# A change to a kernel

A Trainium2 kernel in raw Bass. Each change is traced through the code before it is run; then its result is given, and at the end why.

## The inputs

From the reference program:

~~~python
kernel_name = 'mk_adaln_ffn_d1_seqx_r4_c4f3bc'
~~~

The reference program's inputs, by name, type and shape:

~~~text
x: float32 [8, 256, 512]
cond_2048: float32 [8, 512]
L0_cond_W_ih: float32 [512, 1536]
L0_cond_W_hh: float32 [512, 1536]
L0_cond_b_ih: float32 [1536]
L0_cond_b_hh: float32 [1536]
L0_ffn_w_gate: float32 [512, 8]
L0_ffn_w_gate_up: float32 [8, 512, 512]
L0_ffn_w_down: float32 [8, 256, 512]
L0_ffn_w_sh_gate_up: float32 [512, 2048]
L0_ffn_w_sh_down: float32 [1024, 512]
~~~

## The kernel

This version passes the check below. Parts that the changes do not touch are left out, as marked.

~~~python
from contextlib import ExitStack
import numpy as np
import concourse.bass as bass
from concourse import mybir
ALU = mybir.AluOpType
ACT = mybir.ActivationFunctionType
AX = mybir.AxisListType
F32 = mybir.dt.float32
F16 = mybir.dt.float16
U32 = mybir.dt.uint32
U8 = mybir.dt.uint8
P = 128
B, T, D = 8, 256, 512
KC = 4
E = 8
TB = 32
NBLK = T // TB
N = TB * B
SUB = 16
CH = 2048
NCHUNK = 24
A_SH = 2.0 ** -64
# ... lines 23 to 33 stand in the diff
    def __init__(self, nc, ctx):
        self.nc, self.ctx = nc, ctx
        self.q = {k: [] for k in ("pe", "dve", "act", "sp")}
        self.count = {}
        self.sems = {}
    def sem(self, name):
        self.sems[name] = self.ctx.enter_context(self.nc.semaphore(name))
        self.count[name] = 0
        return name
    def op(self, eng, fn, waits=(), post=None, by=1):
        if post is not None:
            self.count[post] += by
        self.q[eng].append((tuple(w for w in waits if w is not None), fn, post, by))
        return (post, self.count[post]) if post is not None else None
    def play(self, eng, e):
        met = {}
        for waits, fn, post, by in self.q[eng]:
            need = {}
            for s, v in waits:
# ... lines 53 to 60 left out
def adaln_ffn(nc, x, h0, wih, whh, bih, bhh, wr, wgu, wd, ident, iota, y):
    with ExitStack() as ctx:
        f = Flow(nc, ctx)
        def psum(name):
            return ctx.enter_context(nc.psum_tensor(name, [P, 512], F32))
        arena = ctx.enter_context(nc.sbuf_tensor("arena", [P, 212800], U8))
        gi_d = nc.dram_tensor("gi_scratch", [NBLK, P, 12, N], F32)
        def view(off, n, dt):
            size = 2 if dt == F16 else 4
            return arena[:, off:off + n * size].bitcast(dt)
        psG = psum("psG")
        psM = psum("psM")
        psU = [psum("psU0"), psum("psU1")]
# ... lines 74 to 99 stand in the diff
        iot = view(c0 + 896, 8, F32)
# ... lines 101 to 120 stand in the diff
            f.sem(f"st_gi{k}")
        def ld(out, in_, post, *waits):
            return f.op("sp", lambda e: e.dma_start(out, in_), waits, post, 16)
        def pv(fn, *waits):
            return f.op("dve", fn, waits, "prep_v")
        def pa(fn, *waits):
# ... lines 127 to 148 stand in the diff
            return pa(lambda e: e.activation(in_, in_, ACT.Abs, accum_out=out), *waits)
        def spread(k0, nk, *dep):
            v = f.op("pe", lambda e: e.matmul(psM[0:nk, 0:128], gcol[:, k0:k0 + nk], idf[:, :], start=True, stop=True),
                     (*dep, v_a), "prep_p")
            v = pv(lambda e: e.tensor_reduce(mx[0:nk, 40:41], psM[0:nk, 0:128], AX.X, ALU.max), v)
            v = f.op("pe", lambda e: e.matmul(psM[:, 0:nk], mx[0:nk, 40:41].broadcast_to([nk, 128]), idf[0:nk, 0:nk],
                                              start=True, stop=True), (v,), "prep_p")
            return pv(lambda e: e.tensor_scalar(sc[:, k0:k0 + nk], psM[:, 0:nk], 2.0 ** -40, None, ALU.max), v)
        def floors(k0, nk, v):
            bits = sc[:, k0:k0 + nk].bitcast(U32)
            v = pv(lambda e: e.tensor_scalar(bits, bits, 0x7F800000, None, ALU.bitwise_and), v)
            v = pv(lambda e: e.reciprocal(sc[:, 8 + k0:8 + k0 + nk], sc[:, k0:k0 + nk]), v)
            return pv(lambda e: e.tensor_scalar(sc[:, 8 + k0:8 + k0 + nk], sc[:, 8 + k0:8 + k0 + nk],
                                                2.0 ** 14, None, ALU.mult), v)
# ... lines 163 to 241 stand in the diff
            def ready(self):
# ... lines 243 to 255 stand in the diff
                yield None
            for fc in range(12):
                n = 12 * p + fc
                ps = gi_ps[n % 6][:, 0:N]
                while n >= 6 and n - 6 not in v_ev:
# ... lines 261 to 283 stand in the diff
                    yield None
# ... lines 285 to 294 stand in the diff
            p = (s * SUB * B) // N
# ... lines 296 to 319 stand in the diff
                v = pv(lambda e: e.tensor_reduce(mx[0:1, 40:41], psM[0:1, 0:128], AX.X, ALU.max), got["p"])
                got["p"] = f.op("pe", lambda e: e.matmul(psM[:, 0:1], mx[0:1, 40:41].broadcast_to([1, 128]), idf[0:1, 0:1],
                                                         start=True, stop=True), (v,), "prep_p")
            def s3():
# ... lines 324 to 365 stand in the diff
            for c in range(KC):
# ... lines 367 to 416 stand in the diff
        v_x_free = [None] * 3
        v_ah_free = [None] * 3
        v_cb_free = [None]
        v_cmb_free = [None]
        v_d_free = [None] * 4
        turn = [0]
        current_nt = [N]
# ... lines 424 to 427 left out
        def fa(fn, *w):
            return f.op("act", fn, w, "ffn_a")
        def ffn(b, v_h):
# ... lines 431 to 434 left out
            def mm_(out, l_ap, r_ap, st, sp_, waits, post):
                return f.op("pe", lambda e: e.matmul(out, l_ap, r_ap, start=st, stop=sp_), waits,
                            "ffn_p" if post else None)
            for tc in range(ntc):
                for c in range(KC):
                    for i, (ph, pw) in enumerate(PROD):
                        st, sp_ = (c == 0 and i == 0), (c == KC - 1 and i == 2)
# ... lines 442 to 452 left out
            def router_1():
# ... lines 454 to 456 left out
                for k, o in enumerate(TC):
                    a = fa(lambda e, k=k, o=o: e.activation(pr[:, o], lg[:, o], ACT.Exp, bias=sm[:, k:k + 1],
                                                            scale=col(C_IR), accum_out=sm[:, 2 + k:3 + k]), v)
# ... lines 460 to 488 left out
            done = {}
            def unit_cb(i):
                e_ = i // 2
                for tc in range(ntc):
                    for s in range(2):
                        l_ap = cmb[:, tc, s, e_:e_ + 1].broadcast_to([P, 128])
                        last = tc == ntc - 1 and s == 1
# ... lines 496 to 501 left out
            def unit_gu(n_, i):
# ... lines 503 to 510 left out
                for gu, (e_, o) in enumerate(cols):
                    while e_ not in v_gs:
                        yield None
                    for c in range(KC):
                        for j, (ph, pw) in enumerate(PROD):
                            st, sp_ = (c == 0 and j == 0), (c == KC - 1 and j == 2)
                            w_ap = half(W_GU + e_ * 4 + c, pw)[:, o:o + 128]
                            r = mm_(psU[k][:, 256 * gu:256 * gu + nt], w_ap, hh[:, ph, c, 0:nt], st, sp_,
                                    (v_h, v_u_free[k], v_gs[e_], *v_gi_read) if st else (), sp_ and gu == 1)
                            yield nt / 2.4 + 2.5
                return r
            def elementwise(n_, i, r):
                k, x_ = turn[0] % 2, turn[0] % 3
                turn[0] += 1
                t_, a_ = X[x_][:, 0:nt], AH[x_][:, :, 0:nt]
# ... lines 526 to 533 stand in the diff
                        act_now.remove(gate)
                    v = fv(lambda e: e.scalar_tensor_tensor(out=t_, in0=t_, scalar=1.0, in1=g,
                                                            op0=ALU.add, op1=ALU.mult), got["a"])
                    if late_dve:
                        late_dve.pop(0)()
                    al = A_RT if i < 16 else A_SH
# ... lines 540 to 548 left out
                def low():
                    v = fv(lambda e: e.tensor_tensor(a_[:, 1], t_, a_[:, 0], ALU.subtract), got["hi"])
# ... lines 551 to 554 left out
            def unit_down(n_, i):
# ... lines 556 to 559 left out
                for hc in range(4):
                    for j, (pa_, pw) in enumerate(PROD):
                        st, sp_ = (n_ == 0 and j == 0), (n_ == 23 and j == 2)
                        w_ap = half(W_D + d_, pw)[:, hc * 128:hc * 128 + 128]
# ... lines 564 to 579 left out
            for n_, i in enumerate(order):
# ... lines 581 to 587 left out
                if i < 16:
                    if i % 2 == 0:
                        while "v" not in route or (n_ - 1 not in done and not late_ok(n_ - 1)):
                            yield None
                        yield from unit_cb(i)
                    elementwise(n_, i, r)
            yield from unit_down(22, order[22])
            yield from unit_down(23, order[23])
            while finished[0] != b:
# ... lines 597 to 603 stand in the diff
                    budget -= 1700 if current_nt[0] == N else 1000
            elif late_dve:
                late_dve.pop(0)()
                budget -= 500
            for q in splits:
                while q.ready() and budget > 0:
                    q.follow()
                    budget -= 680
            splits[:] = [q for q in splits if not q.over()]
            while work and budget > 0:
                c, fn = work.pop(0)
                fn()
                budget -= c
                if fn.__name__ in ("s1", "s2"):
# ... lines 618 to 624 stand in the diff
        def fill(budget):
            while budget > 0:
                if current[0] is None:
                    if not blocks:
                        return
                    current[0] = blocks.pop(0)
                    begun.add(len(begun) - NBLK + 1)
                c = next(current[0], "end")
                if c == "end":
                    current[0] = None
                    continue
                if c is None:
# ... lines 637 to 656 stand in the diff
                fill(2700.0)
                while act_now:
# ... lines 659 to 670 stand in the diff
        while blocks or current[0] is not None or work or ew or late_dve or splits:
            fill(2700.0)
            while act_now:
                act_now.pop(0)()
            do_work(2500.0)
        block = ctx.enter_context(nc.Block())
        @block.sync
        def _(e):
            f.play("sp", e)
            for s in ("st_y", *(f"st_gi{k}" for k in range(NEV))):
                e.wait_ge(f.sems[s], f.count[s])
        @block.tensor
        def _(e):
            f.play("pe", e)
        @block.vector
        def _(e):
            f.play("dve", e)
        @block.scalar
        def _(e):
            f.play("act", e)
def kernel(x, cond_2048, L0_cond_W_ih, L0_cond_W_hh, L0_cond_b_ih, L0_cond_b_hh, L0_ffn_w_gate,
           L0_ffn_w_gate_up, L0_ffn_w_down, L0_ffn_w_sh_gate_up, L0_ffn_w_sh_down):
    import concourse.bacc as _bacc
    from concourse.bass_utils import run_bass_kernel_spmd as _run
    c = np.ascontiguousarray
    def rows(w):
        k, m = w.shape
        return np.asarray(w).reshape(k // 128, 128, m).transpose(1, 0, 2)
# ... lines 699 to 708 stand in the diff
                                axis=1).reshape(128, 24576)),
        "wd": c(np.concatenate([rows(L0_ffn_w_sh_down), rows(np.asarray(L0_ffn_w_down).reshape(2048, 512))],
                               axis=1).reshape(128, 12288)),
        "ident": np.eye(128, dtype=np.float32),
        "iota": c(np.broadcast_to(np.arange(8, dtype=np.float32), (128, 8))),
    }
# ... lines 715 to 720 left out
    got = r.results[0]["y"]
    return c(got.reshape(128, 8, 4, 32, 8).transpose(4, 1, 3, 2, 0).reshape(8, 256, 512))
~~~

## The check

Each version is built for the chip and then run in the instruction-level simulator with its race detector on. The run must end, and the outputs must be finite and agree with the reference within bounds. A version can fail by a data race, a semaphore race, a deadlock, NaN or inf, wrong values, a read of memory that it has not written, or a refusal by the build. The simulator fills memory that was never written with NaN and refuses most reads of bytes that still belong to an earlier tile.

## Change 1, to the kernel above

~~~diff
--- before.py
+++ after.py
@@ -23,11 +23,13 @@
 A_RT = 2.0 ** -74
 CB = 1024.0
 QUOTA = 4300.0
-WINDOW_0 = 3000.0
-WINDOW = 2000.0
-PRE_MAX = 8
 QUOTA_F = 3150.0
 CATCH_UP = 3600.0
+WINDOW_0 = 2300.0
+WINDOW = 2000.0
+WINDOW_A = 2600.0
+EARLY = 9
+GU_MAX = (0, 2, 4, 6, 8, 10, 12)
 NEV = 4
 BLOCKS = [(32 * k, 32) for k in range(7)] + [(224, 16), (240, 16)]
 class Flow:
@@ -74,26 +76,32 @@
         psD = [psum(f"psD{i}") for i in range(4)]
         SHIFT = 2
         W_HH, W_GU, W_D = 0, 12, 60
-        W_IH = 60 + SHIFT
-        XP = [W_IH + 12 + SHIFT + 4 * k for k in range(2)]
-        EV = XP[1] + 4
-        XALL = W_GU + SHIFT + 32
+        W_IH = 72
+        X_MAX = W_GU + SHIFT + 16
+        D_MAX = W_GU + SHIFT + 32
         U0 = 87 * CH
         def raw(slot, n):
             return view(slot * CH, n * 512, F32)
         def half(slot, part):
             return view(slot * CH + part * 1024, 512, F16)
+        gi_2 = view(U0 + 8192, 3072, F32).rearrange("p (s f n) -> p s f n", s=2, f=12)
         hb = [view(U0 + 4096 * k, 2048, F16).rearrange("p (s c n) -> p s c n", s=2, c=KC) for k in range(2)]
         gi = [view(U0 + 8192 + 6144 * k, 1536, F32).rearrange("p (f n) -> p f n", f=12) for k in range(2)]
         xy = view(U0 + 20480, 1024, F32).rearrange("p (c n) -> p c n", c=KC)
+        xp_raw = U0 + 20480
+        XS = [U0 + 4096, U0 + 24576]
+        ev = [view(o, 256, F32) for o in (71 * CH, 71 * CH + 1024, 86 * CH, 86 * CH + 1024)]
         X = [view(o, 256, F32) for o in (U0 + 24576, U0 + 25600, 86 * CH)]
         AH = [view(o, 512, F16).rearrange("p (s n) -> p s n", s=2) for o in (U0 + 26624, U0 + 27648, 86 * CH + 1024)]
         g0 = U0 + 28672
-        Tt = view(g0, 384, F32).rearrange("p (f m) -> p f m", f=12)
-        g0 += 1536
-        Hs, zh, mm, qq, ww, nn, zc, nc1 = [view(g0 + 128 * k, 32, F32) for k in range(8)]
-        g0 += 1024
-        c0 = U0 + 31232
+        Tt = view(g0, 576, F32).rearrange("p (f m) -> p f m", f=12)
+        g0 += 2304
+        Hs, zh, qq, zc, nc1 = [view(g0 + 128 * k, 32, F32) for k in range(5)]
+        h0f = qq
+        g0 += 640
+        Uv = view(g0, 96, F32)
+        g0 += 384
+        c0 = g0
         idf = view(c0, 128, F32)
         idh = view(c0 + 512, 128, F16)
         sc = view(c0 + 768, 32, F32)
@@ -101,20 +109,18 @@
         bi = view(c0 + 928, 12, F32)
         bh = view(c0 + 976, 12, F32)
         bs = view(c0 + 1024, 12, F32)
-        bhn = view(c0 + 1072, 32, F32)
-        wr_raw = view(c0 + 1200, 32, F32)
-        wr_h = view(c0 + 1328, 64, F16).rearrange("p (s n) -> p s n", s=2)
-        h0f = view(c0 + 1456, 32, F32)
-        hst = [view(c0 + 1584 + 128 * k, 64, F16).rearrange("p (c s n) -> p c s n", s=2, c=KC) for k in range(2)]
-        mx = view(c0 + 1840, 64, F32)
-        gcol = view(c0 + 2096, 16, F32)
-        rt = view(c0 + 2160, 128, F32)
-        cmb = view(c0 + 2672, 32, F16).rearrange("p (t s e) -> p t s e", t=2, s=2)
-        idx = view(c0 + 2736, 16, U32)
-        Uv = view(c0 + 2800, 96, F32)
-        assert c0 + 3184 <= 212800 and g0 <= c0
-        for n_ in ("ld_a", "ld_x0", "ld_x1", "ld_x2", "ld_x3", "ld_ih0", "ld_ih1", "ld_hh0", "ld_hh1", "ld_gu0", "ld_gu1", "ld_gu2", "ld_gu3", "ld_d0", "ld_d1", "ld_d2", "ld_d3", "ld_gi0",
-                   "ld_gi1", "ld_xy", "ld_xp0", "ld_xp1", "st_y", "prep_v", "prep_a", "prep_p", "gi_p", "gi_a",
+        wr_h = view(c0 + 1072, 64, F16).rearrange("p (s n) -> p s n", s=2)
+        hst = [view(c0 + 1200 + 256 * k, 128, F16).rearrange("p (c q n) -> p c q n", q=4, c=KC) for k in range(2)]
+        mx = view(c0 + 1712, 48, F32)
+        gcol = view(c0 + 1904, 16, F32)
+        rt = view(c0 + 1968, 128, F32)
+        wr_raw = rt[:, 0:32]
+        cmb = view(c0 + 2480, 32, F16).rearrange("p (t s e) -> p t s e", t=2, s=2)
+        idx = view(c0 + 2544, 16, U32)
+        assert c0 + 2608 <= 212800
+        for n_ in ("ld_a", "ld_x0", "ld_x1", "ld_ih0", "ld_ih1", "ld_hh0", "ld_hh1", "ld_e0", "ld_e1", "ld_l0", "ld_l1",
+                   *(f"ld_gu{q}" for q in range(6)), *(f"ld_d{q}" for q in range(3)), "ld_gi0",
+                   "ld_gi1", "ld_xy", "ld_xp", "st_y", "prep_v", "prep_a", "prep_p", "gi_p", "gi_a",
                    "gru_p", "gru_v", "gru_a", "ffn_p", "ffn_v", "ffn_a"):
             f.sem(n_)
         for k in range(NEV):
@@ -127,22 +133,20 @@
             return f.op("act", fn, waits, "prep_a")
         def col(k):
             return sc[:, k:k + 1]
-        (PX, PIH, PHH, PR, PH, PGU, PD) = range(7)
-        SX, SIH, SHH, SR, SH_, SGU, SD = range(8, 15)
-        (C_SH, C_TR, C_TN, C_GI, C_NC1, C_IR, C_MIR, C_TG, C_OUT, C_T0, C_T1) = range(16, 27)
-        def piece(w, dst, n, k, sem, *waits):
-            return ld(raw(dst + n * k, n), w[:, 512 * n * k:512 * n * (k + 1)], sem, *waits)
-        v_ihl = [piece(wih, W_IH + SHIFT, 6, q, f"ld_ih{q}") for q in range(2)]
+        (PX0, PIH, PHH, PR, PH, PX, PGU, PD) = range(8)
+        SX0, SIH, SHH, SR, SH_, SX, SGU, SD = range(8, 16)
+        (C_SH, C_TR, C_TN, C_GI, C_GI0, C_IR, C_MIR, C_TG, C_OUT, C_T0, C_T1) = range(16, 27)
+        def piece(w, dst, first, n, sem, *waits):
+            return ld(raw(dst, n), w[:, 512 * first:512 * (first + n)], sem, *waits)
+        v_xp, v_xs, v_gi_piece, v_st = {}, {}, {}, {}
+        def load_xp(p):
+            v_xp[p] = ld(view(xp_raw, 1024, F32), x[:, 1024 * p:1024 * (p + 1)], "ld_xp", v_xs.get(p - 1))
+        load_xp(0)
+        v_ihl = [piece(wih, W_IH + SHIFT + 6 * q, 6 * q, 6, f"ld_ih{q}") for q in range(2)]
         for out, src in ((idf, ident), (h0f, h0), (wr_raw, wr), (iot, iota), (bi, bih), (bh, bhh)):
             v_a = f.op("act", lambda e, out=out, src=src: e.dma_start(out, src), (), "ld_a", 16)
-        v_xl = [piece(x, XALL, 4, q, f"ld_x{q}") for q in range(4)]
-        v_xp, v_xs, v_gi_piece, v_st = {}, {}, {}, {}
-        def load_xp(p):
-            v_xp[p] = ld(raw(XP[p % 2] + SHIFT, 2), x[:, 1024 * p:1024 * (p + 1)], f"ld_xp{p % 2}", v_gi_piece.get(p - 2))
-        load_xp(0)
-        v_hhl = [piece(whh, W_HH + SHIFT, 6, q, f"ld_hh{q}") for q in range(2)]
-        load_xp(1)
-        v_gu = [piece(wgu, W_GU + SHIFT, 12, q, f"ld_gu{q}") for q in range(2)]
+        v_hhl = [piece(whh, W_HH + SHIFT + 6 * q, 6 * q, 6, f"ld_hh{q}") for q in range(2)]
+        v_xl = [piece(x, X_MAX + 7 * q, 2 + 7 * q, 7, f"ld_x{q}") for q in range(2)]
         def rowmax(out, in_, *waits):
             return pv(lambda e: e.tensor_reduce(out, in_, AX.X, ALU.max, apply_absolute_value=True), *waits)
         def rowsum(out, in_, *waits):
@@ -163,79 +167,64 @@
         def prod(out, a, b, k, v):
             return pv(lambda e: e.scalar_tensor_tensor(out=col(out), in0=col(a), scalar=k, in1=col(b),
                                                        op0=ALU.mult, op1=ALU.mult), v)
-        for k in range(4):
-            v_xsum = rowsum(mx[:, k:k + 1], raw(XALL + 4 * k, 4), v_xl[k])
-        v_gu += [piece(wgu, W_GU + SHIFT, 12, q, f"ld_gu{q}", v_xsum) for q in range(2, 4)]
-        v_psg = pv(lambda e: e.memset(psG[:, :], 0.0))
-        rowmax(gcol[:, PR:PR + 1], wr_raw, v_a)
-        rowmax(gcol[:, PH:PH + 1], h0f, v_a)
-        for q in range(2):
-            v = rowmax(mx[:, 8 + q:9 + q], raw(W_IH + SHIFT + 6 * q, 6), v_ihl[q])
-        v = rowmax(gcol[:, PIH:PIH + 1], mx[:, 8:10], v)
-        v = rowmax(gcol[:, PX:PX + 1], mx[:, 0:4], v_xsum)
-        v = spread(0, 2, v)
-        v_sc = floors(0, 2, v)
-        def split(dst, shift, scale, dep, *free):
-            src = raw(dst + shift, 1)
-            hi, lo = half(dst, 0), half(dst, 1)
-            v = pa(lambda e: e.activation(hi, src, ACT.Copy, scale=scale), dep, *free)
+        v_z = [pv(lambda e, k=k: e.memset(hst[k], 0.0)) for k in range(2)][-1]
+        v_x0 = rowmax(gcol[:, PX0:PX0 + 1], view(xp_raw, 1024, F32), v_xp[0])
+        v = rowmax(mx[:, 41:42], raw(W_IH + SHIFT, 6), v_ihl[0])
+        v_ihm = pa(lambda e: e.activation(raw(W_D + 1, 6), raw(W_IH + SHIFT + 6, 6), ACT.Abs, accum_out=mx[:, 42:43]), v_ihl[1])
+        v = rowmax(gcol[:, PIH:PIH + 1], mx[:, 41:43], v, v_ihm)
+        v = spread(PX0, 2, v)
+        v_sc = floors(PX0, 2, v)
+        def split(src, hi, lo, scale, *waits):
+            v = pa(lambda e: e.activation(hi, src, ACT.Copy, scale=scale), *waits)
             return pv(lambda e: e.scalar_tensor_tensor(out=lo, in0=src, scalar=scale, in1=hi,
                                                        op0=ALU.mult, op1=ALU.subtract), v)
         def split_row(base, n, scale, dep, v):
             old = [v] * SHIFT
             for k in range(n):
-                old.append(split(base + k, SHIFT, scale, dep, old[-SHIFT]))
-            return old[-1]
+                old.append(split(raw(base + SHIFT + k, 1), half(base + k, 0), half(base + k, 1), scale, dep(k), old[k]))
+                yield old[-1]
+        def x_raw(k):
+            return view(xp_raw + CH * k, 512, F32)
+        def x_half(p, k, part):
+            return view(XS[p % 2] + CH * k + 1024 * part, 512, F16)
         for k in range(2):
-            v_xs[0] = split(XP[0] + k, SHIFT, col(SX), v_xp[0], v_sc)
-        v_ihs = split_row(W_IH, 12, col(SIH), v_ihl[1], v_sc)
-        for q in range(2):
-            v = rowmax(mx[:, 10 + q:11 + q], raw(W_HH + SHIFT + 6 * q, 6), v_hhl[q])
-        v = rowmax(gcol[:, PHH:PHH + 1], mx[:, 10:12], v)
-        v = spread(2, 3, v)
+            v_xs[0] = split(x_raw(k), x_half(0, k, 0), x_half(0, k, 1), col(SX0), v_xp[0], v_sc)
+        load_xp(1)
+        v_ihs = list(split_row(W_IH, 12, col(SIH), lambda k: v_ihl[k // 6], v_sc))
+        v_late = [piece(wd, D_MAX + 8 * q, EARLY + 8 * q, (8, 7)[q], f"ld_l{q}") for q in range(2)]
+        v_gu = {q: piece(wgu, W_GU + SHIFT + 8 * q, 8 * q, 8, f"ld_gu{q}") for q in range(2)}
+        v_t0 = prod(C_T0, PX0, PIH, 2.0 ** -28, v_sc)
+        v = pv(lambda e: e.tensor_tensor(bs[:, 0:8], bi[:, 0:8], bh[:, 0:8], ALU.add), v_a)
+        vb = pv(lambda e: e.tensor_copy(bs[:, 8:12], bi[:, 8:12]), v_a)
+        rowmax(gcol[:, PR:PR + 1], wr_raw, v_a)
+        rowmax(gcol[:, PH:PH + 1], h0f, v_a)
+        v = rowmax(mx[:, 43:44], raw(W_HH + SHIFT, 6), v_hhl[0])
+        v_hm = pa(lambda e: e.activation(raw(W_D + 1, 6), raw(W_HH + SHIFT + 6, 6), ACT.Abs, accum_out=mx[:, 44:45]),
+                  v_hhl[1], v_ihm)
+        v = rowmax(gcol[:, PHH:PHH + 1], mx[:, 43:45], v, v_hm)
+        v = spread(PHH, 3, v)
         v = pv(lambda e: e.tensor_scalar(col(PH), col(PH), 1.0, None, ALU.max), v)
-        v_s2 = v = floors(2, 3, v)
+        v_s2 = v = floors(PHH, 3, v)
         v_cs = prod(C_SH, SHH, SH_, 1.0, v)
         v_tn = prod(C_TN, PHH, PH, 2.0 ** -28, v)
-        v_t0 = prod(C_T0, PX, PIH, 2.0 ** -28, v)
-        prod(C_IR, PR, PH, 2.0 ** -28, v)
-        prod(C_MIR, PR, PH, -(2.0 ** -28), v)
-        v = pv(lambda e: e.tensor_tensor(bs[:, 0:12], bi[:, 0:12], bh[:, 0:12], ALU.add), v_a)
-        prod(C_GI, C_T0, C_SH, 1.0, v_t0)
-        pv(lambda e: e.tensor_scalar(col(C_TR), col(C_TN), 0.5, None, ALU.mult), v_tn)
-        v = pv(lambda e: e.tensor_copy(bs[:, 4:8], bi[:, 4:8]), v)
-        v = pv(lambda e: e.tensor_scalar(bh, bh, col(C_SH), None, ALU.mult), v)
-        v_bias = pv(lambda e: e.tensor_scalar(bs, bs, col(C_SH), None, ALU.mult), v)
-        v_hhs = split_row(W_HH, 12, col(SHH), v_hhl[1], v_s2)
+        v = pv(lambda e: e.tensor_scalar(bs, bs, col(C_SH), None, ALU.mult), v_cs, vb)
+        v_bias = {0: prod(C_GI0, C_T0, C_SH, 1.0, v_cs)}
         c3 = lambda a: a.rearrange("p (c b) -> p c b", b=B)
-        h03 = c3(h0f)
-        pv(lambda e: e.tensor_copy(c3(bhn), bh[:, 4:8].rearrange("p (c o) -> p c o", o=1).broadcast_to([P, KC, B])), v_bias)
-        v = pv(lambda e: e.tensor_scalar(hst[1][:, :, 0], h03, col(SH_), None, ALU.mult), v_s2)
-        vn = pv(lambda e: e.memset(nc1, -0.5))
-        pv(lambda e: e.tensor_scalar(Hs, h0f, col(SH_), None, ALU.mult))
-        pv(lambda e: e.scalar_tensor_tensor(out=hst[1][:, :, 1], in0=h03, scalar=col(SH_), in1=hst[1][:, :, 0],
-                                            op0=ALU.mult, op1=ALU.subtract), v)
-        pv(lambda e: e.tensor_scalar(nc1, nc1, col(SH_), None, ALU.mult), vn)
-        v = pv(lambda e: e.tensor_scalar(wr_h[:, 0], wr_raw, col(SR), None, ALU.mult), v_s2)
-        pv(lambda e: e.tensor_copy(idh, idf), v_a)
-        v_small = pv(lambda e: e.scalar_tensor_tensor(out=wr_h[:, 1], in0=wr_raw, scalar=col(SR), in1=wr_h[:, 0],
-                                                      op0=ALU.mult, op1=ALU.subtract), v)
         class Splits:
-            def __init__(self, base, n, scale, dep, start, done):
-                self.base, self.n, self.scale, self.dep, self.done = base, n, scale, dep, done
+            def __init__(self, n, aps, scale, dep, start, done):
+                self.n, self.aps, self.scale, self.dep, self.done = n, aps, scale, dep, done
                 self.low = [start] * SHIFT
                 self.high = []
             def ahead(self):
                 k = len(self.high)
-                if k < self.n and k < len(self.low):
-                    src, hi = raw(self.base + SHIFT + k, 1), half(self.base + k, 0)
+                if k < self.n and k < len(self.low) and self.dep(k) is not None:
+                    src, hi, _ = self.aps(k)
                     self.high.append(pa(lambda e: e.activation(hi, src, ACT.Copy, scale=self.scale),
                                         self.dep(k), self.low[k]))
                     return True
             def follow(self):
                 k = len(self.low) - SHIFT
-                src = raw(self.base + SHIFT + k, 1)
-                hi, lo = half(self.base + k, 0), half(self.base + k, 1)
+                src, hi, lo = self.aps(k)
                 self.low.append(pv(lambda e: e.scalar_tensor_tensor(out=lo, in0=src, scalar=self.scale, in1=hi,
                                                                     op0=ALU.mult, op1=ALU.subtract), self.high[k]))
                 self.done(k, self.low[-1])
@@ -243,13 +232,15 @@
                 return len(self.low) - SHIFT < len(self.high)
             def over(self):
                 return len(self.low) - SHIFT == self.n
+        def in_place(base):
+            return lambda k: (raw(base + SHIFT + k, 1), half(base + k, 0), half(base + k, 1))
         PROD = ((0, 0), (0, 1), (1, 0))
         act_now = []
         late_dve = []
         ew = []
         work = []
+        act_work = []
         gi_ps = [psU[0], psU[1], *psD]
-        ev = [view(EV * CH + 1024 * k, 256, F32) for k in range(NEV)]
         v_ev, v_evs = {}, {}
         def input_gates(p):
             while p not in v_xs:
@@ -261,23 +252,27 @@
                     yield None
                 for c in range(KC):
                     for i, (px, pw) in enumerate(PROD):
-                        w_ap = half(W_IH + c * 3 + fc // 4, pw)[:, (fc % 4) * 128:(fc % 4) * 128 + 128]
-                        x_ap = half(XP[p % 2] + c // 2, px)[:, (c % 2) * 256:(c % 2) * 256 + 256]
+                        w_ap = half(W_IH + fc // 4 * 4 + c, pw)[:, (fc % 4) * 128:(fc % 4) * 128 + 128]
+                        x_ap = x_half(p, c // 2, px)[:, (c % 2) * 256:(c % 2) * 256 + 256]
                         st, sp_ = (c == 0 and i == 0), (c == KC - 1 and i == 2)
                         r = f.op("pe", lambda e, ps=ps, w_ap=w_ap, x_ap=x_ap, st=st, sp_=sp_:
                                  e.matmul(ps, w_ap, x_ap, start=st, stop=sp_),
-                                 (v_ihs, v_xs[p], v_ev.get(n - 6)) if st else (), "gi_p" if sp_ else None)
+                                 (v_ihs[fc // 4 * 4 + 3], v_xs[p], v_ev.get(n - 6)) if st else (), "gi_p" if sp_ else None)
                         yield 109.0
                 def evacuate(n=n, fc=fc, ps=ps, r=r):
-                    v_ev[n] = f.op("act", lambda e: e.activation(ev[n % NEV], ps, ACT.Identity, bias=bs[:, fc:fc + 1],
-                                                                 scale=col(C_GI)),
-                                   (r, v_bias, v_evs.get(n - NEV)), "gi_a")
-                    v_evs[n] = ld(gi_d[p, :, fc, :], ev[n % NEV], f"st_gi{n % NEV}", v_ev[n])
-                    v_st.setdefault(p, []).append(v_evs[n])
+                    if p == 0:
+                        o_ap, i_ap, free = gi_2[:, :, fc], ps.rearrange("p (s n) -> p s n", s=2), None
+                    else:
+                        o_ap, i_ap, free = ev[n % NEV], ps, v_evs.get(n - NEV)
+                    cg = col(C_GI if p else C_GI0)
+                    v_ev[n] = f.op("act", lambda e: e.activation(o_ap, i_ap, ACT.Identity, bias=bs[:, fc:fc + 1], scale=cg),
+                                   (r, v_bias[min(p, 1)], free), "gi_a")
+                    if p:
+                        v_evs[n] = ld(gi_d[p, :, fc, :], ev[n % NEV], f"st_gi{n % NEV}", v_ev[n])
+                        v_st.setdefault(p, []).append(v_evs[n])
                 act_now.append(evacuate)
             v_gi_piece[p] = r
             if p + 2 < NBLK:
-                load_xp(p + 2)
                 split_x(p + 2)
             if p == NBLK - 1:
                 while len(v_st.get(p, ())) < 12:
@@ -285,10 +280,11 @@
                 stored = [w for q in v_st.values() for w in q]
                 while not v_gus:
                     yield None
-                for q in range(4):
-                    v_d.append(piece(wd, W_D + SHIFT, 6, q, f"ld_d{q}", r, *v_gus, *stored))
+                for q in range(3):
+                    v_d[q] = piece(wd, W_D + SHIFT + EARLY + 5 * q, EARLY + 5 * q, 5, f"ld_d{q}", r, *v_gus, *stored)
+                v_gi_read.extend((v_ev[12 * NBLK - 1], r, *stored[-4:]))
                 load_xy(0)
-        v_d, v_gus, v_gs, v_ds = [], [], {}, {}
+        v_d, v_gus, v_gs, v_ds = {}, [], {}, {}
         v_gil, v_xyl, v_xys = {}, {}, {}
         def load_gi(s, free):
             off = (s * SUB * B) % N
@@ -296,24 +292,35 @@
             assert len(v_st[p]) == 12
             v_gil[s] = ld(gi[s % 2], gi_d[p, :, :, off:off + SUB * B], f"ld_gi{s % 2}", *v_st[p], free)
         def load_xy(b):
-            v_xyl[b] = ld(xy[:, :, 0:BLOCKS[b][1] * B], of_tokens(x, b), "ld_xy", v_xys.get(b - 1))
+            v_xyl[b] = ld(xy[:, :, 0:BLOCKS[b][1] * B], of_tokens(x, b), "ld_xy", v_xys.get(b - 1, v_xs[NBLK - 1]))
         def of_tokens(a, b):
             t0, nt = BLOCKS[b]
             q, o = t0 // TB, (t0 % TB) * B
             return a[:, 1024 * q:1024 * (q + 1)].rearrange("p (c n) -> p c n", c=KC)[:, :, o:o + nt * B]
-        def max_gu(k):
-            v_mgu.append(rowmax(mx[:, k:k + 1], raw(W_GU + SHIFT + 2 * k, 2), v_gu[k // 6]))
-        v_mgu = []
         splits = []
+        junk = raw(W_GU, 2)
+        bounds, v_sums, v_maxs = [], [], []
+        v_early = []
         def split_x(p):
             def done(k, v):
                 if k == 1:
                     v_xs[p] = v
-            splits.insert(0, Splits(XP[p % 2], 2, col(SX), lambda k: v_xp[p], v_gi_piece.get(p - 2), done))
-        def stages(k0, last, then):
+                    if p + 1 < NBLK:
+                        load_xp(p + 1)
+            splits.insert(0, Splits(2, lambda k: (x_raw(k), x_half(p, k, 0), x_half(p, k, 1)), col(SX),
+                                    lambda k: v_xp.get(p), v_gi_piece[p - 2] if p > 1 else v_sx[0], done))
+        def bound(k, of, *waits):
+            v_sums.append(pa(lambda e: e.activation(junk[:, 0:of.shape[-1]], of, ACT.Abs, accum_out=mx[:, k:k + 1]),
+                             v_sums[-1], *waits))
+            bounded(k)
+        def bounded(k):
+            bounds.append(k)
+            if len(bounds) == 37:
+                scales()
+        def stages(k0, c0_, c1_, then):
             got = {}
             def s1():
-                v = rowmax(gcol[:, k0:k0 + 1], mx[:, 0:24], last())
+                v = rowmax(gcol[:, k0:k0 + 1], mx[:, c0_:c1_], v_sums[-1], v_maxs[-1])
                 got["p"] = f.op("pe", lambda e: e.matmul(psM[0:1, 0:128], gcol[:, k0:k0 + 1], idf[:, :],
                                                          start=True, stop=True), (v, v_a), "prep_p")
             def s2():
@@ -324,42 +331,51 @@
                 v = pv(lambda e: e.tensor_scalar(sc[:, k0:k0 + 1], psM[:, 0:1], 2.0 ** -40, None, ALU.max), got["p"])
                 then(floors(k0, 1, v))
             work.extend([(300, s1), (300, s2), (1200, s3)])
-        def prep_gu():
-            for k in range(PRE_MAX, 24):
-                work.append((1150, lambda k=k: max_gu(k)))
+        def scales():
             def done(k, v):
                 if k % 4 == 3:
                     v_gs[k // 4] = v
                 if k == 47:
                     v_gus.append(v)
-            def then(v):
+            def then_gu(v):
                 v = prod(C_TG, PGU, PH, 2.0 ** -29, v)
-                splits.append(Splits(W_GU, 48, col(SGU), lambda k: v_gu[k // 12], v, done))
-            stages(PGU, lambda: v_mgu[-1], then)
-        def prep_down():
-            bound = [None]
-            def one(k):
-                bound[0] = pa(lambda e: e.activation(raw(W_D, 1), raw(W_D + SHIFT + k, 1), ACT.Abs,
-                                                     accum_out=mx[:, k:k + 1]), v_d[k // 6], bound[0])
-            for k in range(24):
-                work.append((500, lambda k=k: one(k)))
-            def then(v):
+                splits.append(Splits(48, in_place(W_GU), col(SGU), lambda k: v_gu[k // 8], v, done))
+            def then_d(v):
                 v = prod(C_T0, PGU, PH, 2.0 ** 3, v)
                 v = prod(C_T1, C_T0, C_T0, 1.0, v)
                 v = prod(C_OUT, PD, C_T1, 2.0 ** -13, v)
-                splits.append(Splits(W_D, 24, col(SD), lambda k: v_d[k // 6], v, v_ds.__setitem__))
-            stages(PD, lambda: bound[0], then)
+                splits.append(Splits(24, in_place(W_D), col(SD), of_d, v, v_ds.__setitem__))
+            def of_d(k):
+                if k < EARLY:
+                    return v_early[k // 5] if v_gus else None
+                return v_d.get((k - EARLY) // 5)
+            stages(PGU, 0, 24, then_gu)
+            stages(PD, 24, 37, then_d)
         gv = lambda fn, *w: f.op("dve", fn, w, "gru_v")
         ga = lambda fn, *w: f.op("act", fn, w, "gru_a")
-        state = {"lo": v_small, "H": v_small, "zh": None}
+        h03 = c3(h0f)
+        v = pv(lambda e: e.tensor_scalar(hst[1][:, :, 0], h03, col(SH_), None, ALU.mult), v_s2, v_z)
+        vh = pv(lambda e: e.tensor_scalar(Hs, h0f, col(SH_), None, ALU.mult), v_s2)
+        vn = pv(lambda e: e.memset(nc1, -0.5))
+        v_h0 = pv(lambda e: e.tensor_tensor(hst[1][:, :, 2], c3(Hs), hst[1][:, :, 0], ALU.subtract), v, vh)
+        pv(lambda e: e.tensor_scalar(bh, bh, col(C_SH), None, ALU.mult), v_cs)
+        pv(lambda e: e.tensor_scalar(nc1, nc1, col(SH_), None, ALU.mult), vn)
+        v_tr = pv(lambda e: e.tensor_scalar(col(C_TR), col(C_TN), 0.5, None, ALU.mult), v_tn)
+        v_bn = pv(lambda e: e.tensor_copy(Tt[:, 8:12, 32:40],
+                                          bh[:, 8:12].rearrange("p (c o) -> p c o", o=1).broadcast_to([P, KC, B])), v_tr)
+        state = {"lo": v_h0, "H": v_bn, "zh": None}
         whv = [[view((W_HH + c * 3) * CH, 3 * 1024, F16)
                 .rearrange("p (g s c k) -> p g s c k", g=3, s=2, c=KC)[:, :, part] for part in range(2)]
                for c in range(KC)]
         v_hb_free = {}
         block_of = [b for b, (t0, n) in enumerate(BLOCKS) for _ in range(n)]
-        Tf = Tt.rearrange("p f m -> p (f m)")
+        Tin = Tt.rearrange("p f (i m) -> p f m i", i=3)
         U3 = c3(Uv)
-        Ur, Un, Uz = Uv[:, 0:32], Uv[:, 32:64], Uv[:, 64:96]
+        Ur, Uz, Un = Uv[:, 0:32], Uv[:, 32:64], Uv[:, 64:96]
+        def gt_of(t):
+            return gi[t // SUB % 2][:, :, (t % SUB) * B:(t % SUB) * B + B]
+        def place_gates(t, *waits):
+            return ga(lambda e: e.activation(Tt[:, 0:8, 32:40], gt_of(t)[:, 0:8], ACT.Copy), v_gil[t // SUB], *waits)
         def step_pe(t):
             prev = hst[(t + 1) % 2]
             first = True
@@ -367,50 +383,51 @@
                 for part in range(2):
                     for j in range(4):
                         w_ap = whv[c][part][:, :, :, 32 * j:32 * j + 32]
-                        l_ap = prev[:, c].rearrange("p s n -> p (s n)")
-                        o_ap = psG[32 * j:32 * j + 16, 0:384]
+                        l_ap = prev[:, c].rearrange("p q n -> p (q n)")
+                        o_ap = psG[32 * j:32 * j + 32, 0:384]
                         fin = c == KC - 1 and part == 1 and j == 3
                         r = f.op("pe", lambda e, o_ap=o_ap, l_ap=l_ap, w_ap=w_ap, c=c, part=part, j=j:
                                  e.matmul(o_ap, l_ap, w_ap, start=(c == 0 and part == 0), stop=(c == KC - 1 and part == 1),
                                           tile_position=(0, 32 * j)),
-                                 (state["lo"], v_hhs, v_psg) if first else (), "gru_p" if fin else None)
+                                 (state["lo"], v_hhs[0]) if first else (), "gru_p" if fin else None)
                         first = False
             return r
         def step(t, v_mm):
             b = block_of[t]
             tl = t - BLOCKS[b][0]
             s = t // SUB
-            gt = gi[s % 2][:, :, (t % SUB) * B:(t % SUB) * B + B]
+            gt = gt_of(t)
             new = hst[t % 2]
-            t_r = gv(lambda e: e.transpose(Tf[:, 0:128], psG[:, 0:128]), v_mm)
-            t_n = gv(lambda e: e.transpose(Tf[:, 128:256], psG[:, 128:256]))
-            u_r = gv(lambda e: e.tensor_tensor(U3[:, 0:4], Tt[:, 0:4, 0:B], Tt[:, 0:4, B:2 * B], ALU.add), t_r)
-            t_z = gv(lambda e: e.transpose(Tf[:, 256:384], psG[:, 256:384]))
-            g_r = gv(lambda e: e.tensor_tensor(U3[:, 0:4], U3[:, 0:4], gt[:, 0:4, :], ALU.add), u_r, v_gil[s])
-            s_r = ga(lambda e: e.activation(Ur, Ur, ACT.Tanh, scale=col(C_TR)), g_r)
-            u_nz = gv(lambda e: e.tensor_tensor(U3[:, 4:12], Tt[:, 4:12, 0:B], Tt[:, 4:12, B:2 * B], ALU.add), t_z)
-            b_n = gv(lambda e: e.tensor_tensor(Un, Un, bhn, ALU.add), u_nz)
-            g_z = gv(lambda e: e.tensor_tensor(U3[:, 8:12], U3[:, 8:12], gt[:, 8:12, :], ALU.add), u_nz)
-            s_z = ga(lambda e: e.activation(Uz, Uz, ACT.Tanh, scale=col(C_TR)), g_z)
+            t_r = gv(lambda e: e.transpose(Tt[:, 0:4, 0:32], psG[:, 0:128].rearrange("p (f m) -> p f m", m=32)), v_mm)
+            t_zn = gv(lambda e: e.transpose(Tt[:, 4:12, 0:32], psG[:, 128:384].rearrange("p (f m) -> p f m", m=32)),
+                      state["placed"])
+            r_r = gv(lambda e: e.tensor_reduce(U3[:, 0:4], Tin[:, 0:4, 0:B], AX.X, ALU.add), t_r)
+            s_r = ga(lambda e: e.activation(Ur, Ur, ACT.Tanh, scale=col(C_TR)), r_r)
+            r_zn = gv(lambda e: e.tensor_reduce(U3[:, 4:12], Tin[:, 4:12, 0:B], AX.X, ALU.add), t_zn)
+            s_z = ga(lambda e: e.activation(Uz, Uz, ACT.Tanh, scale=col(C_TR)), r_zn)
             q_ = gv(lambda e: e.scalar_tensor_tensor(out=qq, in0=Ur, scalar=1.0, in1=Un, op0=ALU.add, op1=ALU.mult),
-                    s_r, b_n)
+                    s_r, r_zn)
+            w_ = gv(lambda e: e.scalar_tensor_tensor(out=c3(qq), in0=c3(qq), scalar=0.5, in1=gt[:, 8:12, :],
+                                                     op0=ALU.mult, op1=ALU.add), q_)
+            s_n = ga(lambda e: e.activation(qq, qq, ACT.Tanh, scale=col(C_TN)), w_)
             zc_ = gv(lambda e: e.scalar_tensor_tensor(out=zc, in0=Uz, scalar=-1.0, in1=nc1, op0=ALU.add, op1=ALU.mult),
                      s_z)
-            w_ = gv(lambda e: e.scalar_tensor_tensor(out=c3(ww), in0=c3(qq), scalar=0.5, in1=gt[:, 4:8, :],
-                                                     op0=ALU.mult, op1=ALU.add), q_)
-            s_n = ga(lambda e: e.activation(nn, ww, ACT.Tanh, scale=col(C_TN)), w_)
             zh_ = gv(lambda e: e.scalar_tensor_tensor(out=zh, in0=Uz, scalar=1.0, in1=Hs, op0=ALU.add, op1=ALU.mult),
                      state["H"])
-            m_ = gv(lambda e: e.tensor_tensor(mm, zc, nn, ALU.mult), s_n, zc_)
+            m_ = gv(lambda e: e.tensor_tensor(zc, zc, qq, ALU.mult), s_n, zc_)
+            if t + 1 < T:
+                state["placed"] = place_gates(t + 1)
             while act_now:
                 act_now.pop(0)()
-            h_ = gv(lambda e: e.scalar_tensor_tensor(out=Hs, in0=zh, scalar=0.5, in1=mm, op0=ALU.mult, op1=ALU.add), m_)
-            hi_ = gv(lambda e: e.scalar_tensor_tensor(out=new[:, :, 0], in0=c3(zh), scalar=0.5, in1=c3(mm),
+            h_ = gv(lambda e: e.scalar_tensor_tensor(out=Hs, in0=zh, scalar=0.5, in1=zc, op0=ALU.mult, op1=ALU.add), m_)
+            hi_ = gv(lambda e: e.scalar_tensor_tensor(out=new[:, :, 0], in0=c3(zh), scalar=0.5, in1=c3(zc),
                                                       op0=ALU.mult, op1=ALU.add))
-            lo_ = gv(lambda e: e.tensor_tensor(new[:, :, 1], c3(Hs), new[:, :, 0], ALU.subtract), hi_)
+            lo_ = gv(lambda e: e.tensor_tensor(new[:, :, 2], c3(Hs), new[:, :, 0], ALU.subtract), hi_)
             state["H"], state["lo"] = h_, lo_
             dst = hb[b % 2][:, :, :, tl * B:tl * B + B].rearrange("p s c n -> p c s n")
-            state["kept"] = ga(lambda e: e.activation(dst, new, ACT.Copy), lo_, v_hb_free.get(b - 2))
+            src = new.rearrange("p c (s z) n -> p c s z n", s=2)[:, :, :, 0]
+            free = v_gi_piece[NBLK - 2] if b == 1 else v_hb_free.get(b - 2)
+            state["kept"] = ga(lambda e: e.activation(dst, src, ACT.Copy), lo_, free)
             if (t + 1) % SUB == 0 and s + 2 < T // SUB:
                 load_gi(s + 2, w_)
         v_u_free = [None, None]
@@ -526,8 +543,7 @@
                 g, u = psU[k][:, 0:nt], psU[k][:, 256:256 + nt]
                 got = {}
                 def gate():
-                    got["a"] = fa(lambda e: e.activation(t_, g, ACT.Tanh, scale=col(C_TG)), r, v_x_free[x_],
-                                  ("prep_a", f.count["prep_a"]))
+                    got["a"] = fa(lambda e: e.activation(t_, g, ACT.Tanh, scale=col(C_TG)), r, v_x_free[x_], *v_gi_read)
                 def up():
                     if "a" not in got:
                         gate()
@@ -597,7 +613,7 @@
                 yield None
         def late_ok(n_):
             return not ew
-        def do_work(budget):
+        def do_work(budget, a_budget=WINDOW_A):
             if ew:
                 while ew and budget > 0:
                     ew.pop(0)()
@@ -618,7 +634,11 @@
                     break
             for q in splits:
                 while q.ahead():
-                    pass
+                    a_budget -= 560
+            while act_work and a_budget > 0:
+                c, fn = act_work.pop(0)
+                fn()
+                a_budget -= c
         begun = set()
         blocks = []
         current = [None]
@@ -637,20 +657,71 @@
                     return
                 budget -= c
         v_gi_read = []
-        for _ in input_gates(0):
+        x_sums, v_hhs = [], []
+        gates_0 = input_gates(0)
+        def next_gates():
+            for _ in gates_0:
+                if act_now:
+                    break
             while act_now:
                 act_now.pop(0)()
-        while act_now:
-            act_now.pop(0)()
-        load_gi(0, None)
-        load_gi(1, None)
+        def sum_x(k):
+            x_sums.append(rowsum(mx[:, k:k + 1], raw(X_MAX + 2 * k, 2), v_xl[2 * k // 7], v_xl[(2 * k + 1) // 7]))
+        for k in range(7):
+            next_gates()
+            sum_x(k)
+        hh_split = split_row(W_HH, 12, col(SHH), lambda k: v_hhl[k // 6], v_s2)
+        for k in range(12):
+            v_hh_k = next(hh_split)
+            if k % 2 == 1:
+                next_gates()
+        v_hhs.append(v_hh_k)
+        v_gu.update({q: piece(wgu, W_GU + SHIFT + 8 * q, 8 * q, 8, f"ld_gu{q}", x_sums[-1]) for q in range(2, 3)})
+        v = rowmax(gcol[:, PX:PX + 1], mx[:, 0:7], x_sums[-1])
+        v = spread(PX, 1, v)
+        v_sx = [floors(PX, 1, v)]
+        v = prod(C_T0, PX, PIH, 2.0 ** -28, v_sx[0])
+        v_bias[1] = prod(C_GI, C_T0, C_SH, 1.0, v)
+        prod(C_IR, PR, PH, 2.0 ** -28, v_s2)
+        prod(C_MIR, PR, PH, -(2.0 ** -28), v_s2)
+        v = pv(lambda e: e.tensor_scalar(wr_h[:, 0], wr_raw, col(SR), None, ALU.mult), v_s2)
+        pv(lambda e: e.tensor_copy(idh, idf), v_a)
+        v_small = pv(lambda e: e.scalar_tensor_tensor(out=wr_h[:, 1], in0=wr_raw, scalar=col(SR), in1=wr_h[:, 0],
+                                                      op0=ALU.mult, op1=ALU.subtract), v)
+        v_gil[0] = v_gil[1] = v_ev[11]
+        state["placed"] = place_gates(0)
         split_x(1)
-        for k in range(PRE_MAX):
-            max_gu(k)
-        prep_gu()
+        v_sums.append(v_sx[0])
+        def bound_late(k):
+            bound(24 + k, raw(D_MAX + 2 * k, 2 if k < 7 else 1), v_late[2 * k // 8])
+        def bound_gu(k):
+            bound(k, raw(W_GU + SHIFT + 2 * k, 2), v_gu[k // 4])
+        def bound_early(k):
+            bound(32 + k, raw(W_D + SHIFT + 2 * k, 2 if k < 4 else 1), v_early[2 * k // 5],
+                  v_early[min(2 * k + 1, EARLY - 1) // 5])
+        def max_gu(k):
+            v_maxs.append(rowmax(mx[:, k:k + 1], raw(W_GU + SHIFT + 2 * k, 2), v_gu[k // 4], v_sx[0]))
+            bounded(k)
+        def load_gu(q, *waits):
+            v_gu[q] = piece(wgu, W_GU + SHIFT + 8 * q, 8 * q, 8, f"ld_gu{q}", *waits)
+        def load_early(q):
+            v_early.append(piece(wd, W_D + SHIFT + 5 * q, 5 * q, (5, 4)[q], f"ld_e{q}", v_hm))
+        loads = [lambda: load_gu(3, x_sums[-1]), lambda: load_early(0), lambda: load_early(1)]
+        def late_bounded():
+            v = v_sums[-1]
+            loads.extend([lambda: load_gu(4, v), lambda: load_gu(5, v)])
+        for k in range(8):
+            act_work.append((950, lambda k=k: bound_late(k)))
+        act_work.append((0, late_bounded))
+        for k in range(24):
+            if k in GU_MAX:
+                work.append((1150, lambda k=k: max_gu(k)))
+            else:
+                act_work.append((950, lambda k=k: bound_gu(k)))
+        for k in range(5):
+            act_work.append((950, lambda k=k: bound_early(k)))
         do_work(0.0)
         blocks += [input_gates(p) for p in range(1, NBLK)]
-        downs = False
         for t in range(T):
             b = block_of[t]
             while t == BLOCKS[b][0] and b >= 2 and b - 2 not in v_hb_free:
@@ -659,12 +730,15 @@
                     act_now.pop(0)()
                 do_work(2500.0)
             v_mm = step_pe(t)
+            while t == BLOCKS[1][0] and NBLK - 2 not in v_gi_piece:
+                fill(2700.0)
+                while act_now:
+                    act_now.pop(0)()
+                do_work(2500.0)
             fill(QUOTA if t < TB else (CATCH_UP if b - 1 not in begun else QUOTA_F))
             step(t, v_mm)
-            if not downs and v_d:
-                downs = True
-                v_gi_read.append(v_ev[12 * NBLK - 1])
-                prep_down()
+            if loads:
+                loads.pop(0)()
             do_work(WINDOW_0 if t < TB else WINDOW)
             if t + 1 == BLOCKS[b][0] + BLOCKS[b][1]:
                 blocks.append(ffn(b, state["kept"]))
@@ -699,10 +773,10 @@
     arrays = {
         "x": c(np.asarray(x).transpose(2, 1, 0).reshape(4, 128, 8, 256).transpose(1, 2, 0, 3).reshape(128, 8192)),
         "h0": c(rows(np.asarray(cond_2048).T).reshape(128, 32)),
-        "wih": c(rows(L0_cond_W_ih).reshape(128, 4, 3, 512)[:, :, [0, 2, 1]].reshape(128, 6144)),
-        "whh": c(rows(L0_cond_W_hh).reshape(128, 4, 3, 512)[:, :, [0, 2, 1]].reshape(128, 6144)),
-        "bih": c(np.asarray(L0_cond_b_ih).reshape(3, 4, 128)[[0, 2, 1]].reshape(12, 128).T),
-        "bhh": c(np.asarray(L0_cond_b_hh).reshape(3, 4, 128)[[0, 2, 1]].reshape(12, 128).T),
+        "wih": c(rows(L0_cond_W_ih).reshape(128, 4, 3, 512).transpose(0, 2, 1, 3).reshape(128, 6144)),
+        "whh": c(rows(L0_cond_W_hh).reshape(128, 6144)),
+        "bih": c(np.asarray(L0_cond_b_ih).reshape(12, 128).T),
+        "bhh": c(np.asarray(L0_cond_b_hh).reshape(12, 128).T),
         "wr": c(rows(L0_ffn_w_gate).reshape(128, 32)),
         "wgu": c(np.concatenate([rows(L0_ffn_w_sh_gate_up).reshape(128, 4, 4, 512)[:, :, [0, 2, 1, 3]].transpose(0, 2, 1, 3),
                                  np.asarray(L0_ffn_w_gate_up).reshape(8, 4, 128, 512).transpose(2, 0, 1, 3)],
~~~

### Trace

1. Hunks in order.
- Constants: windows, EARLY = 9, GU_MAX.
- Layout: W_IH = 72, X_MAX = 30, D_MAX = 46, `gi_2` over both `gi`, `xp_raw` on `xy`, XS, `ev` in slots 71 and 86, Tt widened to 48 columns, `h0f = qq`.
- Small buffers: `hst` with q = 4, `mx` 48 wide, `wr_raw` inside `rt`, new semaphores.
- Loads: one `ld_xp`, x pieces of 7 slots.
- Prologue: `hst` memsets, the `psG` memset removed, two new ACT `Abs` with `accum_out`, piece-0 scale SX0.
- `Splits` takes `aps`. `input_gates` evacuates piece 0 into `gi_2`.
- Bounds and `scales`, GRU initial state, new `step` with `tensor_reduce`, `place_gates`.
- `gate` waits, `do_work` with an ACT budget, main loop, host gate order r, z, n.

2. Space. U0 = 87·2048 = 178176. g0 = 206848, plus 2304 + 640 + 384 gives c0 = 210176. c0 + 2608 = 212784 ≤ 212800, and the arena size is unchanged. `idx` ends at 2544 + 64 = 2608. It fits with 16 bytes spare.

3. Slots. Raw wih occupies 74..85, halves 72..83, whh raw 2..13, x pieces 30..36 and 37..43, late wd 46..60 (8 + 7). Raw wgu pieces are 14..21, 22..29, 30..37, 38..45, 46..53, 54..61. Pieces 2 and 3 overwrite x and wait `x_sums[-1]`. Pieces 4 and 5 overwrite late wd and wait `v_sums[-1]`, taken after the eighth `bound_late`. Each reuse has its wait.

4. The junk output `raw(W_D + 1, 6)` covers slots 61..66. Late wd ends at 60, so the two do not meet. Early wd (62..70) waits `v_hm`. Slot 61 is written by `load_gu(5)`, whose wait is a later `prep_a` count than `v_hm`. `v_hm` itself waits `v_ihm`. Closed by those tokens.

5. `junk = raw(W_GU, 2)` is slots 12, 13, the last raw whh slots. `bound` waits `v_sums[-1]`, first `v_sx[0]`. That `prep_v` count comes after `v_hh_k`, the last whh low split, so the raw reads have completed.

6. Maxima. `mx[:, 41:43]`: column 41 from `rowmax`, column 42 from `v_ihm`; the second `rowmax` waits both. Columns 43, 44 follow the same form. `spread(PHH, 3, v)` reads `gcol` columns 2, 3, 4. Columns 3 and 4 were posted on `prep_v` earlier than `v`, so the count covers them. Bounds number 7 + 17 + 8 + 5 = 37, filling columns 0..23 and 24..36, which matches both `stages` calls.

7. `xp_raw` chain. `load_xp(p)` waits `v_xs[p-1]`, so only one DMA is in flight on `ld_xp`. `load_xp(1)` is issued after the piece-0 split, and `done` issues p+1 for p = 1..6. XS[0] is `hb[1]`. The copy for b = 1 waits `v_gi_piece[6]`, the last even piece. XS[1] covers X[0], X[1], AH[0], AH[1]. `gate` waits `*v_gi_read`, which holds piece 7's `r`.

8. Piece 0. Seven trips of the first loop and six of the second make 13 `next_gates` calls. Each drains one `evacuate`: call k breaks on the first yield after fc k−1 is appended, and the 13th drains fc = 11. So `v_ev[11]` exists before `v_gil[0]` is set. `gi_2[:, s, fc]` is `gi[s][:, fc]`, 128 columns each, tokens 0..15 and 16..31.

9. Constants on DVE. `v_bias[0] = prod(C_GI0, C_T0, C_SH, 1.0, v_cs)` is posted after the scaled `bs`, so a wait on it covers `bs`. The `bh` scaling waits `v_cs`, a count past the add that read `bh`.

10. Initial state, in `prep_v` order. Let n be the count of `v_h0`.
- n+1: `tensor_scalar(bh, bh, col(C_SH), ...)`, token dropped.
- n+2: `tensor_scalar(nc1, nc1, col(SH_), ...)`, waits `vn`.
- n+3: `v_tr`, waits `v_tn`.
- n+4: `v_bn` copies `bh[:, 8:12]` into `Tt[:, 8:12, 32:40]`, waits `v_tr`.
Is the scaled `bh` complete when `v_bn` reads it? `v_tr` is count n+3, above n+1, so yes.

11. Who orders `nc1` before `zc_`? `zc_` waits `s_z`, which descends from `v_mm`. Step 0's matmul waits `state["lo"]` = `v_h0` (count n) and `v_hhs[0]`. The whh split is issued after this block, so its count exceeds n+4. That covers `nc1`, C_TR and `v_bn` as well.

12. `psG` without its memset. Each matmul now writes `psG[32j:32j+32, 0:384]`, because `l_ap` has q·n = 32 columns. All transposed partitions are written. Slots q = 1, 3 of `hst` are zero from the memsets. `v_z` is the second memset, and the first has the lower count. Each j is its own quadrant, so the four `start` flags clear separate zero regions, as the Trainium skill's page "PSUM — Partial Sum Buffer" states.

13. The reduce. `Tin[p, f, m, i]` = Tt column 16i + m; m in 0..7 reads columns 0..7 (q = 0, high), 16..23 (q = 2, low) and 32..39. Columns 32..39 are written by `place_gates` for f 0..7 and by `v_bn` for f 8..11. Columns 40..47 are never written and never read. `bs[:, 0:8]` holds both biases for r and z, `bs[:, 8:12]` the input bias only, consistent with the host order.

14. Ordering of the placed gates. `r_r` waits `t_r`, but reads columns 32..39, which ACT writes. `t_r` waits only `v_mm`. For t ≥ 1, is `place_gates(t)` ordered before `r_r`? `t_zn` sits between them on the DVE queue and waits `state["placed"]`. `r_r` cannot start before that wait passes, since the Trainium skill's page "PSUM — Partial Sum Buffer" gives the VectorE queue as strict FIFO. Closed by `t_zn`'s wait.

15. The reverse hazard. `place_gates(t+1)` carries only `v_gil`. It follows `s_z` on ACT, which waited `r_zn`, a `gru_v` count above `r_r`. Both reduces are done before the overwrite.

16. `load_gi(s + 2, w_)` at t = 15 overwrites `gi[0]`. The ACT reader `place_gates(15)` is covered through `t_zn`, which precedes `w_`. `place_gates(16)` reads `gi[1]`. At t = 31, `place_gates(32)` needs `v_gil[2]`, set at t = 15. The assert `len(v_st[1]) == 12` at t = 15 needs 144·109 ≈ 15.7 µs of quota, at 4300 per step, once `split_x(1)` finishes.

17. In-place chain. `qq` is `h0f`; its prologue readers precede `v_hhs[0]`. `zh_` reads `Uz` after `zc_`, which waited `s_z`. `h_` waits `m_`, above `zh_`. The next `q_` overwrites `qq` after `v_mm`, which waited `lo_`.

18. Late buffers. `ev[0..1]` in slot 71: early wd ends at 70, and `v_d[0]` (71..75) waits `*stored`. X[2] and AH[2] alias `ev[2..3]`; `stored[-4:]` are n = 92..95, one per `ev`. The ACT line writing AH and most of the router's `rt` waits are left out.

19. Down split. `then_d` rewrites C_T0 after waits far past `v_bias[1]`. `half(W_D + 0)` = slot 60 is raw wgu. `of_d` holds back until `v_gus` is non-empty, and `ahead` waits `dep(k)` and `low[0]`. Is the wgu low split of k = 46 (slot 60, DVE) ordered before this ACT write? `low[0]` is C_OUT's token, posted when `then_d` ran. That is two or three steps after `then_gu`, long before 48 splits finish. `dep(0)` = `v_early[0]`, a DMA count. `v_gus` is only tested in Python and is not passed as a wait.

20. Is there an indirect edge? ACT's `high[47]` waited `low` of k = 45, which read slot 59 only. The lows of k = 46, 47 are issued in one `do_work`, and the down `ahead` follows in the same call, with no ACT instruction between that waits on DVE. If 46 fell in an earlier step, slot 61 still has the problem: down high 1 waits only C_OUT, while low 47 reads slot 61. `done(47)` fires in `do_work`'s follow loop, and the `ahead` loop directly after issues down highs 0 and 1.

21. Weighing. Space, operands and GRU ordering close. Step 20 leaves ACT's write of `half(61, 0)` unordered against DVE's read of `raw(61)` in the last wgu low split. It sits inside the first blocks, ahead of any output comparison. The forecast is a data race on slots 60–61.

Verdict before the run: it fails with a data race (chance of passing: 10 in 100).

### Result

The version failed with a data race.

~~~text
RaceCondition: Single-core race (core 0)
WRITE(arena) without proper synchronization with prior op READ(arena) which is DVE instruction #614, but this WRITE is only synchronized with DVE instructions through #613.
Prior Instruction I-19939 : DVE TensorScalarPtr wait:S[prep_a]>=126 out=[dt.float16@arena_set+59904:[[106400, 128], [1, 512]]] in=[dt.float32@arena_set+30720:[[53200, 128], [1, 512]], dt.float32@arena_set+52750:[[53200, 128], [1, 1]], dt.float16@arena_set+59392:[[106400, 128], [1, 512]]] op0=AluOpType.mult reverse0=False op1=AluOpType.subtract reverse1=False apply_transpose=False is_tensor_scalar_addr=False is_scalar_tensor_tensor=True is_tensor_tensor_scan=False negate_second_output=False  update:S[prep_v]++1
Current Instruction I-27947 : ACT Activation out=[dt.float16@arena_set+61440:[[106400, 128], [1, 512]]] in=[dt.float32@arena_set+31744:[[53200, 128], [1, 512]], 0, dt.float32@arena_set+52751:[[53200, 128], [1, 1]], 0] func=ActivationFunctionType.Copy  update:S[prep_a]++1
~~~

## Trying a fix

Steps 19 and 20 found it. DVE #614 is wgu low 46, reading raw slot 60 (30720·4 bytes); I-27947 is down high 0 writing it (61440·2). ACT is covered only through #613. `ahead` must pass the `v_gus` token, which also protects slot 61.

~~~diff
--- before.py
+++ after.py
@@ -221,5 +221,5 @@
                     src, hi, _ = self.aps(k)
                     self.high.append(pa(lambda e: e.activation(hi, src, ACT.Copy, scale=self.scale),
-                                        self.dep(k), self.low[k]))
+                                        self.dep(k), self.low[k], *v_gus))
                     return True
             def follow(self):
~~~

Down highs 0 and 1 are issued only once `v_gus` holds low 47's token, so ACT now waits past both DVE reads, of slots 60 and 61. The wgu highs see an empty list. The token belongs to an instruction already queued, so no cyclic wait arises, and no count or space changes. Remaining risk is a later race over the aliased buffers X, AH or `rt`, or wrong values, hidden by this early stop. Chance of passing: 72 in 100.

The patched version passed the check.

The run confirms that the added wait removes the reported race and that nothing later fails the check; the patched version was not run on a chip. It cures the fault. `ahead` serves every `Splits` object, so an x high issued after `v_gus` fills also takes the wait, which `of_d`'s split alone needed. No other printed place was seen to need mending.

## Why change 1 failed

Engines synchronize only through semaphores, as the Trainium skill's page "Trainium Architecture — The Big Picture" states. Before the change every wd load waited on `*v_gus` and the split waited on `v_d[k // 6]`, so that order reached ACT through the load; the early loads wait only on `v_hm`. A chip could be harmed too (not run): the low split could read overwritten bytes and produce wrong weight residuals.

The trace in hindsight. Step 19 decided it: `v_gus` is tested but not passed as a wait. Step 21 led with slot 61; the message names slot 60 only, and the patched version orders both.

Step 8, "the 13th drains fc = 11", is false: call k drains fc k−1, so the 12th does, and the 13th finds the generator exhausted.

Step 20, "read slot 59 only", is false: low 45 also reads `half(57, 0)`. Its "down high 1 waits only C_OUT" is false too: that high also waits on `dep(1)`, the DMA count `v_early[0]`, which orders nothing against the DVE reads.

The result settles step 20's doubt about k = 46: no indirect edge covers it. Step 18 left the AH and `rt` lines open as unprinted.

To carry over. When a change moves a load earlier and drops its waits, list what those waits ordered transitively for the load's consumers on other engines. A Python test such as `if v_gus` fixes issue order only; order between two engines must come from a wait: the instruction's own, one of an earlier instruction on its queue, or one behind a token that it waits for.
